# Two convolutional linear-attention residual blocks on 16x16 feature maps

A Trainium2 kernel in raw Bass, and a series of changes to it. Each change is traced through the code, then its result is given.

The kernel runs two attention blocks over 16 images of 128 channels and 16x16 positions, handled as eight pairs, on separate tensor, vector, scalar and pool queues that only semaphores order. Each block applies a group norm, 1x1 products, a convolution through band matrices that the pool builds in the four slots of `tband`, and an attention. Block 0's attention and block 1's front share one pipelined loop of steps, in which block 1's products start at step `FRONT1` = 11 and `n = step - FRONT1`. The eight PSUM banks serve many uses in turn, the `ring_a` to `ring_e` buffers are two deep, and `band_parts` is allocated once `rings` has been released. A count such as `s_gn`, `s_x1` or `s_half` hands each bank or buffer from its last reader to its next writer.

## The inputs

The reference program's inputs, by name, type and shape:

~~~text
x: float32 [16, 128, 16, 16]
L0_conv_g_norm: float32 [128]
L0_conv_q_w1: float32 [128, 128]
L0_conv_q_dw: float32 [128, 1, 3, 3]
L0_conv_k_w1: float32 [128, 128]
L0_conv_k_dw: float32 [128, 1, 3, 3]
L0_conv_v_w1: float32 [128, 128]
L0_conv_v_dw: float32 [128, 1, 3, 3]
L0_conv_out_w: float32 [128, 128]
L0_conv_g_out: float32 [128]
L1_conv_w_qkv: float32 [384, 128]
L1_conv_w_dw: float32 [384, 1, 5, 5]
L1_conv_w_pw: float32 [384, 8, 1, 1]
L1_conv_w_proj: float32 [128, 256]
L1_conv_bn_gamma: float32 [128]
L1_conv_bn_beta: float32 [128]
L1_conv_bn_mean: float32 [128]
L1_conv_bn_var: float32 [128]
~~~

## The kernel

This version passes the check below. Parts that the changes do not touch are left out, as marked.

~~~python
from contextlib import ExitStack
import concourse.bass as bass
from concourse import mybir
F32 = mybir.dt.float32
F32R = mybir.dt.float32r
I32 = mybir.dt.int32
ALU = mybir.AluOpType
ACT = mybir.ActivationFunctionType
AX = mybir.AxisListType
P = 128
C = 128
B, HH, WW = 16, 16, 16
NPOS = HH * WW
PAIRS = B // 2
PC = 2 * NPOS
XL, XH = 4, 4
CG = 8
NG = 3 * C // CG
GT = C // CG
HD0 = 16
HD1 = 8
NH1 = C // HD1
K0, K1 = 3, 5
PITCH0 = WW + K0 // 2
PITCH1 = WW + K1 // 2
PAD = 16
FRONT1 = 11
GN1 = ((0, 2, 8), (2, 5, 11), (5, 8, 14))
TSLOTS = 4
EPS = 1e-5
ATT_EPS = 1e-15
RSQRT_MAGIC = 1597463007.0
NEWTON = 3
def conv_blocks_kernel(nc, x, g_norm, q_w1, q_dw, k_w1, k_dw, v_w1, v_dw, out_w, g_out,
                       w_qkv, w_dw, w_pw, w_proj, bn_gamma, bn_beta, bn_mean, bn_var, out):
    ctx = ExitStack()
    with ctx:
        def sb(name, shape, dt=F32):
            return ctx.enter_context(nc.sbuf_tensor(name, shape, dt))
        def sem(name):
            return ctx.enter_context(nc.semaphore(name))
# ... lines 42 to 90 left out
        dwst0 = cflat[0:CG, W0 + 13 * C:W0 + 13 * C + NG * K0 * K0]
        dwst1 = cflat[0:CG, W0 + 17 * C:W0 + 17 * C + NG * K1 * K1]
        with nc.sbuf_tensor("rings", [P, 5, 2, PC], F32) as rings:
            ring_a, ring_b, ring_c, ring_d, ring_e = (rings[:, n] for n in range(5))
        band_parts = sb("band_parts", [P, TSLOTS, 2, K1 * C], F32R)
        with nc.sbuf_tensor("taps0", [P, NG * K0 * PITCH0], F32) as taps0:
            pass
        cin_parts = sb("cin_parts", [P, TSLOTS, 2, B * HH], F32R)
        bank = [ctx.enter_context(nc.psum_tensor(f"bank{n}", [P, 512], F32)) for n in range(8)]
        gn_sums = bank[0], bank[4], bank[7]
        s_x = [sem(f"x_quarter{n}_loaded") for n in range(4)]
        s_w0 = sem("block0_weights_loaded")
        s_w = sem("other_weights_loaded")
        s_dw = sem("taps_loaded")
        s_zero = sem("tap_rows_zeroed")
        s_z0 = sem("tap_rows0_ready")
        s_z1 = sem("tap_rows1_ready")
        s_t0 = sem("taps0_shifted")
        s_t1 = sem("taps1_shifted")
# ... lines 110 to 169 left out
        block = ctx.enter_context(nc.Block())
        def tile(t, xl):
            return t[:, xl * P:(xl + 1) * P]
        def image(t, b):
            return t.rearrange("p (n y b) -> p n y b", b=2, y=HH)[:, :, :, b]
        def image3(t, b):
            return t.rearrange("p (l h y b) -> p l h y b", l=XL, h=XH, b=2)[:, :, :, :, b]
        def natural(t):
            return t.rearrange("p (y h l) -> p l h y", h=XH, l=XL)
        def head_q(h):
            return cpos[:, 0, :, :, h * HD0:(h + 1) * HD0].rearrange("p i x d -> p (i x) d")
# ... lines 181 to 198 left out
        def _(pool):
            g = nc.gpsimd
            links = [0]
            def link(ins):
                links[0] += 1
                ins.then_inc(s_pool, 1)
                pool.wait_ge(s_pool, links[0])
# ... lines 206 to 209 left out
            def block_diagonal(m, w):
                mw = m[:, :].rearrange("p (n w) -> p n w", w=w)
                link(g.affine_select(out=mw, in_=mw, compare_op=ALU.is_ge, fill=0.0, base=0,
                                     pattern=[[-w, P // w], [0, w]], channel_multiplier=1))
                return g.affine_select(out=mw, in_=mw, compare_op=ALU.is_ge, fill=0.0, base=w - 1,
                                       pattern=[[w, P // w], [0, w]], channel_multiplier=-1)
# ... lines 216 to 244 left out
            with pool.Fori(0, NG // TSLOTS) as it:
                for j in range(TSLOTS):
                    pool.wait_ge(s_grp, it * TSLOTS + (j + 1))
                    src = d0[:, bass.ds(it * TSLOTS + j, 1), :, 0:WW].rearrange("p g k n -> p (g k) n")
                    g.tensor_tensor(out=tband[:, j, 0:K0 * C].rearrange("p (k x o) -> p k x o", k=K0, o=CG),
                                    in0=src.unsqueeze(3).broadcast_to([P, K0, WW, CG]),
                                    in1=mask_c[:, :].unsqueeze(1).unsqueeze(1).broadcast_to([P, K0, WW, CG]),
                                    op=ALU.mult).then_inc(s_tb, 1)
            def mask_v(i, ready):
                for b in range(2):
                    last = g.tensor_scalar(ring_v[:, i % 2, b, :, 0:C], cpos[:, 2, i], mask_b[:, b:b + 1], 1.0,
                                           ALU.mult, ALU.mult)
                last.then_inc(ready, 1)
# ... lines 258 to 269 left out
            for t in range(3):
                with pool.Fori(0, GT // TSLOTS) as it:
                    for j in range(TSLOTS):
                        pool.wait_ge(s_lo, it * TSLOTS + (t * GT + j + 1))
                        src = d1[:, bass.ds(it * TSLOTS + j, 1), t, :, 0:WW].rearrange("p h k n -> p (h k) n")
                        w = pwv[:, bass.ds(it * TSLOTS + j, 1), t, :]
                        g.tensor_tensor(out=tband[:, j, :].rearrange("p (k x o) -> p k x o", k=K1, o=CG),
                                        in0=src.unsqueeze(3).broadcast_to([P, K1, WW, CG]),
                                        in1=w.unsqueeze(1).broadcast_to([P, K1, WW, CG]),
                                        op=ALU.mult).then_inc(s_tb, 1)
            pool.wait_ge(s_ce, 2 + NG)
            for i in range(PAIRS):
                pool.wait_ge(s_kv, PAIRS + i - 1)
                mask_v(i, s_v1)
        @block.scalar
        def _(act):
# ... lines 286 to 306 left out
            a.mul(owt[:, :], bank[0][:, 3 * C:4 * C], 0.5).then_inc(s_wte, 1)
            def normed(n, src, dst):
                act.wait_ge(s_ln, n + 1)
                for xl in range(XL):
                    last = a.activation(tile(dst, xl), tile(src, xl), ACT.Identity,
                                        scale=ln_s[:, n % 2, xl:xl + 1], bias=ln_b[:, n % 2, xl:xl + 1])
                last.then_inc(s_nrm, 1)
            def xg(i):
                if i >= 2:
                    act.wait_ge(s_xgt, i - 1)
                for b in range(2):
                    n = 2 * i + b
                    last = a.activation(image3(ring_a[:, i % 2, :], b), natural(xin[:, n * NPOS:(n + 1) * NPOS]),
                                        ACT.Identity, scale=gn_s[:, n:n + 1], bias=gn_b[:, n:n + 1])
                last.then_inc(s_xg, 1)
            def front_normed(i):
                if i >= 2:
                    act.wait_ge(s_nrm_t, i - 1)
                normed(i, bank[i % 2][:, :], ring_b[:, i % 2, :])
            def xn(i):
                act.wait_ge(s_nrm_t, i + 1)
                if i >= 2:
                    act.wait_ge(s_qkv, 3 * (i - 1))
                a.copy(ring_c[:, i % 2, :], bank[2 + i % 2][:, :]).then_inc(s_xn, 1)
            act.wait_ge(s_gn, 1)
            xg(0)
            for step in range(PAIRS + 2):
                if 0 <= step - 2 < PAIRS:
                    xn(step - 2)
                if step + 1 < PAIRS:
                    if step + 1 == PAIRS // 2:
                        act.wait_ge(s_gn, 2)
                    xg(step + 1)
                if 0 <= step - 1 < PAIRS:
                    front_normed(step - 1)
            act.wait_ge(s_wt, 2)
            a.copy(w1t[:, :], bank[4][:, 0:3 * C])
            a.copy(pw[:, :, :].rearrange("p g c -> p (g c)"), bank[2][:, 0:3 * C])
            a.copy(wpt[:, :, :].rearrange("p t c -> p (t c)"), bank[3][:, 0:2 * C]).then_inc(s_wte, 1)
            for h in range(C // HD0):
                for b in range(2):
                    last = a.copy(image3(xres[:, h, :], b), natural(xin[:, (2 * h + b) * NPOS:(2 * h + b + 1) * NPOS]))
                last.then_inc(s_xp, 1)
                act.wait_ge(s_qs, h + 1)
                a.activation(head_q(h), head_q(h), ACT.Exp).then_inc(s_qe, 1)
            def k_exp(i):
                act.wait_ge(s_kn, i + 1)
                if i >= 2:
                    act.wait_ge(s_kt, i - 1)
                for b in range(2):
                    n = 2 * i + b
                    last = a.activation(image(ring_a[:, i % 2, :], b), image(bank[0][:, :], b), ACT.Exp,
                                        bias=kneg[:, n:n + 1], accum_out=ksum[:, n:n + 1])
                last.then_inc(s_ke, 1)
            def q_out(i):
                if i >= 2:
                    act.wait_ge(s_o, i - 1)
                a.copy(ring_b[:, i % 2, :], bank[1][:, :]).then_inc(s_qc, 1)
            def k_out(i):
                act.wait_ge(s_kt, i + 1)
                if i >= 2:
                    act.wait_ge(s_cx, i - 1)
                a.copy(ring_c[:, i % 2, :], bank[2][:, :]).then_inc(s_kp, 1)
            def tanh(i):
                act.wait_ge(s_o, i + 1)
                if i >= 2:
                    act.wait_ge(s_pr, i - 1)
                a.activation(ring_d[:, i % 2, :], bank[4][:, :], ACT.Tanh, scale=0.5).then_inc(s_th, 1)
            def z_normed(i):
                if i >= 2:
                    act.wait_ge(s_zt, i - 1)
                normed(PAIRS + i, bank[5 + i % 2][:, :], ring_e[:, i % 2, :])
            def xg1(i):
                act.wait_ge(s_gn, 3 + [i < i1 for i0, i1, _ in GN1].index(True))
                act.wait_ge(s_kt, PAIRS) if i < 2 else act.wait_ge(s_qkv, 3 * PAIRS + 3 * (i - 1))
                for b in range(2):
                    n = 2 * i + b
                    last = a.activation(image(ring_a[:, i % 2, :], b), image(xres[:, i, :], b),
                                        ACT.Identity, scale=gn_s[:, n:n + 1], bias=gn_b[:, n:n + 1])
                last.then_inc(s_xg1, 1)
            def front1(i):
                act.wait_ge(s_cin, 3 * PAIRS + 3 * i + 1)
                act.wait_ge(s_o, PAIRS) if i < 2 else act.wait_ge(s_qt1, i - 1)
                a.activation(ring_b[:, i % 2, :], bank[0][:, :], ACT.Relu).then_inc(s_q1, 1)
                act.wait_ge(s_cin, 3 * PAIRS + 3 * i + 2)
                act.wait_ge(s_cx, PAIRS) if i < 2 else act.wait_ge(s_kv, i - 1)
                a.activation(ring_c[:, i % 2, :], bank[1][:, :], ACT.Relu).then_inc(s_k1, 1)
                act.wait_ge(s_cin, 3 * PAIRS + 3 * i + 3)
                for b in range(2):
                    last = a.activation(ring_v[:, i % 2, b, :, 0:C],
                                        bank[2][:, :].rearrange("p (x c) -> p x c", x=XL),
                                        ACT.Copy, scale=mask_b[:, b:b + 1])
                last.then_inc(s_v1, 1)
            def q_out1(n):
                act.wait_ge(s_qt1, n + 1)
                act.wait_ge(s_pr, PAIRS) if n < 2 else act.wait_ge(s_num, n - 1)
                a.activation(ring_d[:, n % 2, :].rearrange("p (b n y) -> p b n y", b=2, y=HH),
                             bank[3][:, :].rearrange("p (n y b) -> p b n y", b=2, y=HH),
                             ACT.Copy if n < PAIRS else ACT.Relu).then_inc(s_qc1, 1)
            def half_out(i):
                act.wait_ge(s_ot, i + 1)
                a.copy(half0[:, i, :], bank[7][:, :]).then_inc(s_half, 1)
            for step in range(FRONT1 + PAIRS + 4):
                if 0 <= step - 3 < PAIRS:
                    tanh(step - 3)
                if 0 <= step - 1 < PAIRS:
                    q_out(step - 1)
                if 0 <= step - 5 < PAIRS:
                    z_normed(step - 5)
                if 0 <= step - 1 < PAIRS:
                    k_out(step - 1)
                if step < PAIRS:
                    k_exp(step)
                n = step - FRONT1
                if 0 <= n - 1 < PAIRS:
                    q_out1(n - 1)
                if 0 <= n - 4 < PAIRS:
                    half_out(n - 4)
                if 0 <= n < PAIRS:
                    front1(n)
                if 0 <= n + 1 < PAIRS:
                    xg1(n + 1)
            act.wait_ge(s_num, PAIRS)
            act.wait_ge(s_ot, PAIRS)
            for g in range(NG):
                if g >= TSLOTS:
                    act.wait_ge(s_grp, NG + g + 1)
                a.copy(cin_parts[:, g % TSLOTS, 0, :], cin[:, g, :])
                act.wait_ge(s_tb, NG + g + 1)
                a.copy(band_parts[:, g % TSLOTS, 0, :], tband[:, g % TSLOTS, :]).then_inc(s_hi, 1)
            def k_relu(i):
                act.wait_ge(s_kv, PAIRS + i - 1)
                a.activation(ring_c[:, i % 2, :], cpos[:, 1, i].rearrange("p x c -> p (x c)"),
                             ACT.Relu).then_inc(s_k1, 1)
            def half1_out(i):
                act.wait_ge(s_ot, PAIRS + i + 1)
                if i >= 2:
                    act.wait_ge(s_fin, i - 1)
                a.copy(ring_a[:, i % 2, :], bank[7][:, :]).then_inc(s_half, 1)
            def y_out(i):
                act.wait_ge(s_y, i + 1)
                if i >= 2:
                    act.wait_ge(s_out[i % 2], 16 * (i // 2))
                for b in range(2):
                    last = a.copy(natural(ring_b[:, i % 2, b * NPOS:(b + 1) * NPOS]), image3(xres[:, i, :], b))
                last.then_inc(s_yp, 1)
# ... lines 453 to 462 left out
        def _(dve):
            v = nc.vector
            links = [0]
            def link(ins, meanwhile=None):
                links[0] += 1
                n = links[0]
                ins.then_inc(s_chain, 1)
                if meanwhile:
                    meanwhile.pop(0)()
                dve.wait_ge(s_chain, n)
            def rsqrt(dst, var, n, work=None):
                w, y, t = newt[:, 0, 0:n], newt[:, 1, 0:n], newt[:, 2, 0:n]
                link(v.tensor_scalar(w, var, EPS, None, ALU.add), work)
                link(v.tensor_scalar(y.bitcast(I32), w.bitcast(I32), -0.5, RSQRT_MAGIC, ALU.mult, ALU.add), work)
                for k in range(NEWTON):
                    link(v.tensor_tensor(t, y, y, ALU.mult), work)
                    link(v.scalar_tensor_tensor(out=t, in0=t, scalar=-0.5, in1=w, op0=ALU.mult, op1=ALU.mult), work)
                    link(v.scalar_tensor_tensor(out=y if k < NEWTON - 1 else dst, in0=t, scalar=1.5, in1=y,
                                                op0=ALU.add, op1=ALU.mult), work)
            def tap_rows():
                dve.wait_ge(s_dw, 16 * 4)
                for n, (zrow, st, ks, pitch, ready) in enumerate(((zrow0, dwst0, K0, PITCH0, s_z0),
                                                                  (zrow1, dwst1, K1, PITCH1, s_z1))):
                    dve.wait_ge(s_zero, n + 1)
                    rows = zrow[:, PAD:PAD + NG * ks * pitch].rearrange("c (r n) -> c r n", n=pitch)
                    v.tensor_copy(rows[:, :, 0:ks],
                                  st.rearrange("c (r k) -> c r k", k=ks)[:, :, ::-1]).then_inc(ready, 1)
            def small_masks():
                v.tensor_reduce(mask_c[:, :], ident[:, :].rearrange("p (j o) -> p o j", o=CG), op=ALU.add, axis=AX.X)
                link(v.tensor_reduce(mask_b[:, :], ident[:, :].rearrange("p (h y b) -> p b h y", h=XH, b=2),
                                     op=ALU.add, axis=AX.XY))
                for s in range(2):
                    for xl in range(XL):
                        last = v.tensor_copy(ring_v[:, s, :, xl, C], mask_b[:, :])
                last.then_inc(s_mask, 1)
            def fold_batchnorm():
                dve.wait_ge(s_w, 16 * 8)
                for t in range(3):
                    v.tensor_copy(pwrep[:, t], pwst[:, t, :].unsqueeze(1).broadcast_to([P, WW, CG]))
                rsqrt(bn_inv[:, :], vecs[:, 5:6], 1)
                link(v.tensor_tensor(bn_bias[:, :], bn_inv[:, :], vecs[:, 2:3], ALU.mult))
                v.tensor_scalar(wproj, wproj, bn_bias[:, :], None, ALU.mult).then_inc(s_bnw, 1)
                link(v.tensor_tensor(bn_inv[:, :], bn_bias[:, :], vecs[:, 4:5], ALU.mult))
                v.tensor_tensor(bn_bias[:, :], vecs[:, 3:4], bn_inv[:, :], ALU.subtract)
            def gn_aggregate(c, b0, n):
                for b in range(b0, b0 + n):
                    last = v.bn_aggr(gmv[:, b, :], gstats[:, b, :])
                last.then_inc(s_gnv, 1)
            def gn_variance(c, b0, n, ps):
                m, d = gtmp[:, 0, 0:n], gtmp[:, 1, 0:n]
                dve.wait_ge(s_gnp, 2 * c + 1)
                dve.wait_ge(s_gnv, 2 * c + 1)
                link(v.tensor_copy(m, ps[:, 0:n]))
                link(v.tensor_tensor(d, gmv[:, b0:b0 + n, 0], m, ALU.subtract))
                link(v.tensor_tensor(d, d, d, ALU.mult))
                v.tensor_tensor(gmv[:, b0:b0 + n, 1], gmv[:, b0:b0 + n, 1], d, ALU.add).then_inc(s_gnv, 1)
            def gn_scale(c, b0, n, ps):
                dve.wait_ge(s_gnp, 2 * c + 2)
                link(v.tensor_copy(gtmp[:, 2, 0:n], ps[:, B:B + n]))
                rsqrt(gn_s[:, b0:b0 + n], gtmp[:, 2, 0:n], n)
                v.scalar_tensor_tensor(out=gn_b[:, b0:b0 + n], in0=gtmp[:, 0, 0:n], scalar=-1.0,
                                       in1=gn_s[:, b0:b0 + n], op0=ALU.mult, op1=ALU.mult).then_inc(s_gn, 1)
            def moments(n, src, work):
                if n >= 1:
                    dve.wait_ge(s_lmv, n)
                for xl in range(XL):
                    last = v.bn_stats(lstats[:, xl, :], tile(src, xl))
                link(last, work)
                if n >= 2:
                    dve.wait_ge(s_ln, n - 1)
                for xl in range(XL):
                    last = v.bn_aggr(lmv[:, n % 2, xl, :], lstats[:, xl, :])
                last.then_inc(s_lmv, 1)
            def conv_in(t, i, ps):
                v.transpose(cin[:, t * GT:(t + 1) * GT, 32 * i:32 * i + 32],
                            ps[:, :].rearrange("p (x g c) -> p g x c", x=XL, c=CG)).then_inc(s_cin, 1)
            def x_stats(b0, b1):
                for b in range(b0, b1):
                    if b % 4 == 0:
                        dve.wait_ge(s_x[b // 4], 16)
                    last = v.bn_stats(gstats[:, b, :], xin[:, b * NPOS:(b + 1) * NPOS])
                return last
# ... lines 545 to 549 left out
            for step in range(PAIRS + 3):
                work = []
                if 0 <= step - 3 < PAIRS:
                    def unit(t, i=step - 3):
                        u = 3 * i + t
                        dve.wait_ge(s_qkv, u + 1)
                        conv_in(t, i, bank[4 + u % 4])
                    work = [lambda t=t: unit(t) for t in range(3)]
                if step < PAIRS:
                    dve.wait_ge(s_xgt, step + 1)
                    moments(step, bank[step % 2][:, :], work)
                for left in work:
                    left()
                if step == 0:
                    link(x_stats(3 * B // 4, B))
                    gn_aggregate(1, B // 2, B // 2)
                if step == 1:
                    gn_variance(1, B // 2, B // 2, bank[7])
                if step == 2:
# ... lines 569 to 576 left out
            def conv_out(n):
                dve.wait_ge(s_grp, TSLOTS + 2 * (n + 1))
                for j in range(2):
                    t, g = divmod((2 * n + j) % NG, GT)
                    last = v.transpose(cpos[:, t, :, :, g * CG:(g + 1) * CG],
                                       bank[n % 2][:, j * B * HH:(j + 1) * B * HH])
                last.then_inc(s_ce, 1)
            def over_head(t):
                return t[:, :].unsqueeze(2).broadcast_to([P, PAIRS * XL, HD0])
            def q_shift(h):
                dve.wait_ge(s_ce, 2 + h + 1)
                if h:
                    dve.wait_ge(s_qs, h)
                link(v.tensor_reduce(qmax[:, :], head_q(h), op=ALU.max, axis=AX.X))
                v.tensor_tensor(head_q(h), head_q(h), over_head(qmax), ALU.subtract).then_inc(s_qs, 1)
            def q_scale(h):
                dve.wait_ge(s_qe, h + 1)
                if h:
                    dve.wait_ge(s_qn, h)
                link(v.tensor_reduce(qsum[:, :], head_q(h), op=ALU.add, axis=AX.X))
                link(v.reciprocal(qsum[:, :], qsum[:, :]))
                v.tensor_tensor(head_q(h), head_q(h), over_head(qsum), ALU.mult).then_inc(s_qn, 1)
# ... lines 599 to 607 left out
            def k_max(i):
                dve.wait_ge(s_kq, i + 1)
                v.tensor_reduce(kneg[:, 2 * i:2 * i + 2],
                                bank[0][:, :].rearrange("p (n y b) -> p b n y", b=2, y=HH),
                                op=ALU.max, axis=AX.XY, negate=True).then_inc(s_kn, 1)
            def ctx_mask(i):
                dve.wait_ge(s_ke, i + 1)
                link(v.reciprocal(krec[:, 2 * i:2 * i + 2], ksum[:, 2 * i:2 * i + 2]))
                dve.wait_ge(s_cx, i + 1)
                if i >= 2:
                    dve.wait_ge(s_o, i - 1)
                for b in range(2):
                    last = v.scalar_tensor_tensor(
                        out=ctxm[:, i % 2, b, 0:C], in0=bank[3][:, b * C:(b + 1) * C],
                        scalar=krec[:, 2 * i + b:2 * i + b + 1], in1=mask16[:, :], op0=ALU.mult, op1=ALU.mult)
                last.then_inc(s_cm, 1)
            def silu(i):
                dve.wait_ge(s_th, i + 1)
                v.scalar_tensor_tensor(out=ring_d[:, i % 2, :], in0=ring_d[:, i % 2, :], scalar=1.0,
                                       in1=bank[4][:, :], op0=ALU.add, op1=ALU.mult).then_inc(s_sl, 1)
            def x1(i):
                dve.wait_ge(s_zt, i + 1)
                dve.wait_ge(s_xp, i + 1)
                v.scalar_tensor_tensor(out=xres[:, i, :], in0=bank[7][:, :], scalar=vecs[:, 1:2],
                                       in1=xres[:, i, :], op0=ALU.mult, op1=ALU.add).then_inc(s_x1, 1)
            def x1_stats(i):
                dve.wait_ge(s_x1, i + 1)
                for b in range(2):
                    last = v.bn_stats(gstats[:, 2 * i + b, :], image(xres[:, i, :], b))
                for c, (i0, i1, _) in enumerate(GN1):
                    if i == i1 - 1:
                        link(last)
                        gn_aggregate(2 + c, 2 * i0, 2 * (i1 - i0))
            def kv_mask(n):
                dve.wait_ge(s_kv, n + 1)
                dve.wait_ge(s_o, PAIRS) if n < 2 else dve.wait_ge(s_num, n - 1)
                for b in range(2):
                    o = b * (C + 1)
                    v.tensor_tensor(ctxm[:, n % 2, b, 0:C], bank[4][:, o:o + C], mask8[:, :], ALU.mult)
                    last = v.tensor_scalar(ctxm[:, n % 2, b, C:C + NH1],
                                           mask8[:, :].rearrange("p (h d) -> p h d", d=HD1)[:, :, 0],
                                           bank[4][:, o + C:o + C + 1], None, ALU.mult)
                last.then_inc(s_kvm, 1)
            def attn_div(n):
                dve.wait_ge(s_num, n + 1)
                dve.wait_ge(s_zt, PAIRS) if n < 2 else dve.wait_ge(s_ot, n - 1)
                s = n % 2
                tiles = [bank[5 + b][:, 0:2 * (C + NH1)].rearrange("p (j c) -> p j c", j=2) for b in range(2)]
                for b in range(2):
                    last = v.tensor_scalar(den[:, s, b, :, :], tiles[b][:, :, C:C + NH1], ATT_EPS, None, ALU.add)
                link(last)
                dv = den[:, s, :, :, :].rearrange("p b j h -> p (b j h)")
                link(v.reciprocal(dv, dv))
                for b in range(2):
                    last = v.tensor_tensor(
                        ring_e[:, s, 2 * b * C:2 * (b + 1) * C].rearrange("p (j h d) -> p j h d", j=2, d=HD1),
                        tiles[b][:, :, 0:C].rearrange("p j (h d) -> p j h d", d=HD1),
                        den[:, s, b, :, :].unsqueeze(3).broadcast_to([P, 2, NH1, HD1]), ALU.mult)
                last.then_inc(s_div, 1)
            for step in range(FRONT1 + PAIRS + 3):
                work = []
                n = step - FRONT1
                if 0 <= step - 6 < PAIRS:
                    work.append(lambda: x1(step - 6))
                for c, (i0, i1, at) in enumerate(GN1):
                    if step == at + 1:
                        gn_scale(2 + c, 2 * i0, 2 * (i1 - i0), gn_sums[c])
                if 0 <= step - 4 < PAIRS:
                    dve.wait_ge(s_pr, step - 4 + 1)
                    moments(PAIRS + step - 4, bank[5 + step % 2][:, :], work)
                for left in work:
                    left()
                if 0 <= step - 3 < PAIRS:
                    silu(step - 3)
                if 0 <= step - 2 < PAIRS:
                    ctx_mask(step - 2)
                if 0 <= step - 6 < PAIRS:
                    x1_stats(step - 6)
                if step < PAIRS:
                    k_max(step)
                if 0 <= n - 3 < PAIRS:
                    attn_div(n - 3)
                if 0 <= n - 2 < PAIRS:
                    kv_mask(n - 2)
                for c, (i0, i1, at) in enumerate(GN1):
                    if step == at:
                        gn_variance(2 + c, 2 * i0, 2 * (i1 - i0), gn_sums[c])
                if 0 <= n < PAIRS:
                    for t in range(3):
                        dve.wait_ge(s_qkv, 3 * PAIRS + 3 * n + t + 1)
                        conv_in(t, n, bank[t])
            def low_parts(g):
                if g >= TSLOTS:
                    dve.wait_ge(s_grp, NG + g + 1)
                dve.wait_ge(s_hi, g + 1)
                for part, whole in ((cin_parts, cin[:, g, :]), (band_parts, tband[:, g % TSLOTS, :])):
                    last = v.tensor_tensor(part[:, g % TSLOTS, 1, :], whole,
                                           part[:, g % TSLOTS, 0, :].bitcast(F32), ALU.subtract)
                last.then_inc(s_lo, 1)
            dve.sem_inc(s_lo, TSLOTS)
            for g in range(3):
                low_parts(g)
            for n in range(NG // 2, NG):
                for g in (2 * (n - NG // 2) + 3, 2 * (n - NG // 2) + 4):
                    if g < NG:
                        low_parts(g)
                conv_out(n)
            def y(i):
                dve.wait_ge(s_fin, i + 1)
                for b in range(2):
                    r = image(xres[:, i, :], b)
                    last = v.scalar_tensor_tensor(
                        out=r, in0=bank[2][:, b * NPOS:(b + 1) * NPOS].rearrange("p (n y) -> p n y", y=HH),
                        scalar=bn_bias[:, :], in1=r, op0=ALU.add, op1=ALU.add)
                last.then_inc(s_y, 1)
# ... lines 723 to 730 left out
        def _(pe):
            t_ = nc.tensor
            def transposes(dst, src):
                for xl in range(XL):
                    last = t_.transpose(tile(dst, xl), src(xl), ident[:, :])
                return last
            def product(dst, stationary, moving, start=True, stop=True):
                return t_.matmul(dst, stationary, moving, start=start, stop=stop, skip_group_check=True)
            def gn_mean(c, k, b0, n, ps):
                pe.wait_ge(s_gnv, 2 * c + k + 1)
                product(ps[:, B * k:B * k + n], mean4[:, :], gmv[:, b0:b0 + n, k]).then_inc(s_gnp, 1)
            pe.wait_ge(s_const, 1)
            for k in range(2):
# ... lines 744 to 750 left out
            for step in range(PAIRS + 3):
                if step < PAIRS:
                    i = step
                    pe.wait_ge(s_xg, i + 1)
                    if i >= 2:
                        pe.wait_ge(s_nrm, i - 1)
                    transposes(bank[i % 2], lambda xl: tile(ring_a[:, i % 2, :], xl)).then_inc(s_xgt, 1)
                if 0 <= step - 2 < PAIRS:
                    i = step - 2
                    pe.wait_ge(s_nrm, i + 1)
                    if i >= 2:
                        pe.wait_ge(s_xn, i - 1)
                    transposes(bank[2 + i % 2], lambda xl: tile(ring_b[:, i % 2, :], xl)).then_inc(s_nrm_t, 1)
                if 0 <= step - 3 < PAIRS:
                    i = step - 3
                    pe.wait_ge(s_xn, i + 1)
                    for t in range(3):
                        u = 3 * i + t
                        if u >= 4:
                            pe.wait_ge(s_cin, u - 3)
                        if u == 3:
                            pe.wait_ge(s_gn, 2)
                        for xl in range(XL):
                            last = product(tile(bank[4 + u % 4], xl), tile(ring_c[:, i % 2, :], xl),
# ... lines 775 to 782 left out
            pe.wait_ge(s_w, 16 * 8)
            pe.wait_ge(s_cin, 3 * PAIRS)
            for n in range(3):
                t_.transpose(tile(bank[4], n), wst[4 + n], ident[:, :])
# ... lines 787 to 808 left out
            pe.wait_ge(s_nrm, PAIRS)
            pe.wait_ge(s_cin, 3 * PAIRS)
            conv(0, K0)
            def conv_in_parts():
                order = [K1 // 2] + [k for k in range(K1) if k != K1 // 2]
                with pe.Fori(0, NG // TSLOTS) as it:
                    for j in range(TSLOTS):
# ... lines 816 to 818 left out
                        for q_band, q_in in ((0, 0), (0, 1), (1, 0)):
                            if (q_band, q_in) == (0, 0):
                                pe.wait_ge(s_hi, it * TSLOTS + (j + 1))
                            elif q_in:
                                pe.wait_ge(s_lo, it * TSLOTS + (TSLOTS + j + 1))
                            src = cin_parts[:, j, q_in, :].rearrange("p (i n) -> p i n", i=PAIRS)
                            for k in order:
                                dy = k - K1 // 2
                                lo, hi = max(0, -dy), min(HH, HH - dy)
                                last = product(dst[:, :, 2 * lo:2 * hi],
# ... lines 829 to 831 left out
                                               stop=q_band == 1 and k == order[-1])
                        last.then_inc(s_grp, 1)
            def kq_transpose(i):
                if i == 0:
                    pe.wait_ge(s_ce, 2 + NG // 2)
                    pe.wait_ge(s_qn, C // HD0)
                else:
                    pe.wait_ge(s_ke, i)
                    pe.wait_ge(s_qc, i)
                transposes(bank[0], lambda xl: cpos[:, 1, i, xl])
                transposes(bank[1], lambda xl: cpos[:, 0, i, xl]).then_inc(s_kq, 1)
            def k_back(i):
                pe.wait_ge(s_ke, i + 1)
                if i >= 1:
                    pe.wait_ge(s_kp, i)
                transposes(bank[2], lambda xl: tile(ring_a[:, i % 2, :], xl)).then_inc(s_kt, 1)
            def context(i):
                pe.wait_ge(s_kp, i + 1)
                pe.wait_ge(s_vm, i + 1)
                if i >= 1:
                    pe.wait_ge(s_cm, i)
                for xl in range(XL):
                    last = product(bank[3][:, 0:2 * C], tile(ring_c[:, i % 2, :], xl), ring_v[:, i % 2, :, xl, 0:C],
                                   start=xl == 0, stop=xl == XL - 1)
                last.then_inc(s_cx, 1)
            def attend(i):
                pe.wait_ge(s_cm, i + 1)
                pe.wait_ge(s_qc, i + 1)
                if i >= 1:
                    pe.wait_ge(s_sl, i)
                for b in range(2):
                    last = product(image(bank[4][:, :], b), ctxm[:, i % 2, b, 0:C], image(ring_b[:, i % 2, :], b))
                last.then_inc(s_o, 1)
            def project(i):
                pe.wait_ge(s_sl, i + 1)
                if i >= 2:
                    pe.wait_ge(s_nrm, PAIRS + i - 1)
                for xl in range(XL):
                    last = product(tile(bank[5 + i % 2], xl), tile(ring_d[:, i % 2, :], xl), owt[:, :])
                last.then_inc(s_pr, 1)
            def z_transpose(i):
                pe.wait_ge(s_nrm, PAIRS + i + 1)
                if i >= 1:
                    pe.wait_ge(s_x1, i)
                transposes(bank[7], lambda xl: tile(ring_e[:, i % 2, :], xl)).then_inc(s_zt, 1)
            pe.wait_ge(s_wte, 2)
            def qkv1(i):
                pe.wait_ge(s_xg1, i + 1)
                w = w1t[:, :].rearrange("p (h t e) -> p t h e", t=3, e=HD1)
                for t, (free, free0) in enumerate(((s_q1, s_qc), (s_k1, s_kp), (s_v1, s_kp))):
                    if i == 0:
                        pe.wait_ge(s_ke, PAIRS)
                        pe.wait_ge(free0, PAIRS)
                    else:
                        pe.wait_ge(free, i)
                    for xl in range(XL):
                        last = product(tile(bank[t], xl), tile(ring_a[:, i % 2, :], xl), w[:, t])
                    last.then_inc(s_qkv, 1)
            def q_transpose1(n, src):
                if n == 0:
                    pe.wait_ge(s_cm, PAIRS)
                else:
                    pe.wait_ge(s_qc1, n)
                transposes(bank[3], src).then_inc(s_qt1, 1)
            def kv_product(n):
                pe.wait_ge(s_k1, n + 1)
                pe.wait_ge(s_v1, n + 1)
                if n == 0:
                    pe.wait_ge(s_gn, 4)
                else:
                    pe.wait_ge(s_kvm, n)
                for xl in range(XL):
                    last = product(bank[4][:, 0:2 * (C + 1)], tile(ring_c[:, n % 2, :], xl), ring_v[:, n % 2, :, xl, :],
                                   start=xl == 0, stop=xl == XL - 1)
                last.then_inc(s_kv, 1)
            def attend1(n):
                pe.wait_ge(s_kvm, n + 1)
                pe.wait_ge(s_qc1, n + 1)
                if n == 0:
                    pe.wait_ge(s_nrm, 2 * PAIRS)
                else:
                    pe.wait_ge(s_div, n)
                for b in range(2):
                    for j in range(2):
                        last = product(bank[5 + b][:, j * (C + NH1):(j + 1) * (C + NH1)],
                                       tile(ring_d[:, n % 2, :], 2 * b + j), ctxm[:, n % 2, b, :])
                last.then_inc(s_num, 1)
            def o_transpose(n):
                pe.wait_ge(s_div, n + 1)
                if n == 0:
                    pe.wait_ge(s_gn, 5)
                else:
                    pe.wait_ge(s_half, n)
                transposes(bank[7], lambda xl: tile(ring_e[:, n % 2, :], xl)).then_inc(s_ot, 1)
            for step in range(FRONT1 + PAIRS + 4):
                n = step - FRONT1
                for c, (i0, i1, at) in enumerate(GN1):
                    if step == at + 1:
                        gn_mean(2 + c, 1, 2 * i0, 2 * (i1 - i0), gn_sums[c])
                if 0 <= step - 6 < PAIRS:
                    z_transpose(step - 6)
                if 0 <= step - 4 < PAIRS:
                    project(step - 4)
                if 0 <= step - 3 < PAIRS:
                    attend(step - 3)
                if 0 <= step - 2 < PAIRS:
                    context(step - 2)
                if 0 <= step - 1 < PAIRS:
                    k_back(step - 1)
                if step < PAIRS:
                    kq_transpose(step)
                for c, (i0, i1, at) in enumerate(GN1):
                    if step == at:
                        pe.wait_ge((s_ke, s_sl, s_x1)[c], PAIRS)
                        gn_mean(2 + c, 0, 2 * i0, 2 * (i1 - i0), gn_sums[c])
                if 0 <= n - 3 < PAIRS:
                    attend1(n - 3)
                if 0 <= n - 2 < PAIRS:
                    kv_product(n - 2)
                if 0 <= n - 1 < PAIRS:
                    pe.wait_ge(s_q1, n)
                    q_transpose1(n - 1, lambda xl: tile(ring_b[:, (n - 1) % 2, :], xl))
                if 0 <= n - 4 < PAIRS:
                    o_transpose(n - 4)
                if 0 <= n < PAIRS:
                    qkv1(n)
            pe.wait_ge(s_v1, PAIRS)
            conv_in_parts()
            def final(i):
                pe.wait_ge(s_half, PAIRS + i + 1)
                if i >= 1:
                    pe.wait_ge(s_y, i)
                product(bank[2][:, :], wpt[:, 0, :], half0[:, i, :], stop=False)
                product(bank[2][:, :], wpt[:, 1, :], ring_a[:, i % 2, :], start=False).then_inc(s_fin, 1)
# ... lines 966 to 976 left out
_INS = ["x", "L0_conv_g_norm", "L0_conv_q_w1", "L0_conv_q_dw", "L0_conv_k_w1", "L0_conv_k_dw", "L0_conv_v_w1",
        "L0_conv_v_dw", "L0_conv_out_w", "L0_conv_g_out", "L1_conv_w_qkv", "L1_conv_w_dw", "L1_conv_w_pw",
        "L1_conv_w_proj", "L1_conv_bn_gamma", "L1_conv_bn_beta", "L1_conv_bn_mean", "L1_conv_bn_var"]
def kernel(**inputs):
# ... lines 981 to 986 left out
    for name in _INS:
        a = _np.ascontiguousarray(inputs[name])
        arrays[f"in_{name}_dram"] = a
        args.append(nc.dram_tensor(f"in_{name}_dram", a.shape, _mybir.dt.from_np(a.dtype), kind="ExternalInput").ap())
    shape = inputs["x"].shape
    args.append(nc.dram_tensor("out_dram", shape, _mybir.dt.float32, kind="ExternalOutput").ap())
# ... lines 993 to 996 left out
~~~

## The check

Each version is built for the chip and then run in the instruction-level simulator with its race detector on. The run must end, and the outputs must be finite and agree with the reference within bounds. A version can fail by a data race (a PSUM bank conflict among them), a semaphore race, a deadlock, NaN or inf, wrong values, a read of memory that it has not written, or a refusal by the build. The simulator fills memory that was never written with NaN and refuses most reads of bytes that still belong to an earlier tile.

## Change 1, to the kernel above

~~~diff
--- before.py
+++ after.py
@@ -25,6 +25,7 @@
 PITCH1 = WW + K1 // 2
 PAD = 16
 FRONT1 = 11
+EARLY = 2
 GN1 = ((0, 2, 8), (2, 5, 11), (5, 8, 14))
 TSLOTS = 4
 EPS = 1e-5
@@ -331,12 +332,12 @@
             act.wait_ge(s_gn, 1)
             xg(0)
             for step in range(PAIRS + 2):
-                if 0 <= step - 2 < PAIRS:
-                    xn(step - 2)
                 if step + 1 < PAIRS:
                     if step + 1 == PAIRS // 2:
                         act.wait_ge(s_gn, 2)
                     xg(step + 1)
+                if 0 <= step - 2 < PAIRS:
+                    xn(step - 2)
                 if 0 <= step - 1 < PAIRS:
                     front_normed(step - 1)
             act.wait_ge(s_wt, 2)
@@ -406,6 +407,15 @@
             def half_out(i):
                 act.wait_ge(s_ot, i + 1)
                 a.copy(half0[:, i, :], bank[7][:, :]).then_inc(s_half, 1)
+            def high_parts(g):
+                if g < TSLOTS:
+                    act.wait_ge((s_qt1, s_kv, s_num, s_ot)[g], PAIRS)
+                else:
+                    act.wait_ge(s_grp, NG + g + 1)
+                act.wait_ge(s_cin, 6 * PAIRS)
+                a.copy(cin_parts[:, g % TSLOTS, 0, :], cin[:, g, :])
+                act.wait_ge(s_tb, NG + g + 1)
+                a.copy(band_parts[:, g % TSLOTS, 0, :], tband[:, g % TSLOTS, :]).then_inc(s_hi, 1)
             for step in range(FRONT1 + PAIRS + 4):
                 if 0 <= step - 3 < PAIRS:
                     tanh(step - 3)
@@ -516,17 +526,21 @@
                 link(v.tensor_tensor(d, gmv[:, b0:b0 + n, 0], m, ALU.subtract))
                 link(v.tensor_tensor(d, d, d, ALU.mult))
                 v.tensor_tensor(gmv[:, b0:b0 + n, 1], gmv[:, b0:b0 + n, 1], d, ALU.add).then_inc(s_gnv, 1)
-            def gn_scale(c, b0, n, ps):
+            def gn_scale(c, b0, n, ps, work=None):
                 dve.wait_ge(s_gnp, 2 * c + 2)
                 link(v.tensor_copy(gtmp[:, 2, 0:n], ps[:, B:B + n]))
-                rsqrt(gn_s[:, b0:b0 + n], gtmp[:, 2, 0:n], n)
+                rsqrt(gn_s[:, b0:b0 + n], gtmp[:, 2, 0:n], n, work)
                 v.scalar_tensor_tensor(out=gn_b[:, b0:b0 + n], in0=gtmp[:, 0, 0:n], scalar=-1.0,
                                        in1=gn_s[:, b0:b0 + n], op0=ALU.mult, op1=ALU.mult).then_inc(s_gn, 1)
-            def moments(n, src, work):
-                if n >= 1:
-                    dve.wait_ge(s_lmv, n)
-                for xl in range(XL):
-                    last = v.bn_stats(lstats[:, xl, :], tile(src, xl))
+            def tile_stats(n, src, xl):
+                if xl == 0:
+                    if n >= 1:
+                        dve.wait_ge(s_lmv, n)
+                    dve.wait_ge(s_xgt, n + 1) if n < PAIRS else dve.wait_ge(s_pr, n - PAIRS + 1)
+                return v.bn_stats(lstats[:, xl, :], tile(src, xl))
+            def moments(n, src, work, begun=0):
+                for xl in range(begun, XL):
+                    last = tile_stats(n, src, xl)
                 link(last, work)
                 if n >= 2:
                     dve.wait_ge(s_ln, n - 1)
@@ -556,7 +570,6 @@
                         conv_in(t, i, bank[4 + u % 4])
                     work = [lambda t=t: unit(t) for t in range(3)]
                 if step < PAIRS:
-                    dve.wait_ge(s_xgt, step + 1)
                     moments(step, bank[step % 2][:, :], work)
                 for left in work:
                     left()
@@ -664,17 +677,22 @@
                         tiles[b][:, :, 0:C].rearrange("p j (h d) -> p j h d", d=HD1),
                         den[:, s, b, :, :].unsqueeze(3).broadcast_to([P, 2, NH1, HD1]), ALU.mult)
                 last.then_inc(s_div, 1)
+            dve.sem_inc(s_lo, TSLOTS)
             for step in range(FRONT1 + PAIRS + 3):
                 work = []
                 n = step - FRONT1
                 if 0 <= step - 6 < PAIRS:
                     work.append(lambda: x1(step - 6))
+                begun = 0
                 for c, (i0, i1, at) in enumerate(GN1):
-                    if step == at + 1:
-                        gn_scale(2 + c, 2 * i0, 2 * (i1 - i0), gn_sums[c])
+                    if step == at + 1 + (c == 0):
+                        if 0 <= step - 4 < PAIRS:
+                            begun = XL - 1
+                            work[0:0] = [lambda xl=xl: tile_stats(PAIRS + step - 4, bank[5 + step % 2][:, :], xl)
+                                         for xl in range(begun)]
+                        gn_scale(2 + c, 2 * i0, 2 * (i1 - i0), gn_sums[c], work)
                 if 0 <= step - 4 < PAIRS:
-                    dve.wait_ge(s_pr, step - 4 + 1)
-                    moments(PAIRS + step - 4, bank[5 + step % 2][:, :], work)
+                    moments(PAIRS + step - 4, bank[5 + step % 2][:, :], work, begun)
                 for left in work:
                     left()
                 if 0 <= step - 3 < PAIRS:
@@ -704,7 +722,6 @@
                     last = v.tensor_tensor(part[:, g % TSLOTS, 1, :], whole,
                                            part[:, g % TSLOTS, 0, :].bitcast(F32), ALU.subtract)
                 last.then_inc(s_lo, 1)
-            dve.sem_inc(s_lo, TSLOTS)
             for g in range(3):
                 low_parts(g)
             for n in range(NG // 2, NG):
@@ -926,7 +943,7 @@
             for step in range(FRONT1 + PAIRS + 4):
                 n = step - FRONT1
                 for c, (i0, i1, at) in enumerate(GN1):
-                    if step == at + 1:
+                    if c and step == at + 1:
                         gn_mean(2 + c, 1, 2 * i0, 2 * (i1 - i0), gn_sums[c])
                 if 0 <= step - 6 < PAIRS:
                     z_transpose(step - 6)
@@ -951,6 +968,8 @@
                 if 0 <= n - 1 < PAIRS:
                     pe.wait_ge(s_q1, n)
                     q_transpose1(n - 1, lambda xl: tile(ring_b[:, (n - 1) % 2, :], xl))
+                if step == GN1[0][2] + 1:
+                    gn_mean(2, 1, 0, 2 * GN1[0][1], gn_sums[0])
                 if 0 <= n - 4 < PAIRS:
                     o_transpose(n - 4)
                 if 0 <= n < PAIRS:
~~~

The change adds an uncalled `high_parts`, runs `xg` before `xn`, interleaves `tile_stats` and `x1` with `gn_scale`, delays the first group's second `gn_mean` and `gn_scale`, and raises `s_lo` earlier. Two things are to be checked: whether all block 0 reads of `tband` have ended when `s_lo` is raised, and whether each interleaved `tile_stats` follows its `project` and the previous `bn_aggr` of `lstats`.

`conv_out(n)` waits for `s_grp` at `TSLOTS + 2 * (n + 1)`. `kq_transpose(0)` needs `s_ce` at `2 + NG // 2`, 26; the vector queue's attention loop has no `conv_out`, and the closing loop starts at 24. So `conv_out(23)`, with its wait for 52, lies ahead of the moved `dve.sem_inc(s_lo, TSLOTS)`. 52 is the grant of 4 plus all 48 block 0 groups, so every `tband` slot is free. The pool's fifth block 1 write waits for `s_lo` at 5, which `low_parts(0)` gives.

`tile_stats` is interleaved only in vector step 10, with n = 14; at steps 12 and 15 `step - 4` is out of range. `rsqrt` has 2 + 3 * 3 = 11 links, enough to pop three `tile_stats` and `x1(4)` in order. The first waits for `s_lmv` at 14, the `bn_aggr` of n = 13, and `s_pr` at 7, `project(6)` into `bank[5]`. The others follow on a strict FIFO. `project(6)` needs `s_sl` at 7 from step 9, and tensor step 9 supplies `s_gnp` at 6.

Verdict: it passes the check.

Result: the version passed the check.

## Change 2, on top of change 1

This one passes the check and is taken as given; a later change starts from it.

~~~diff
--- before.py
+++ after.py
@@ -436,14 +436,10 @@
                     front1(n)
                 if 0 <= n + 1 < PAIRS:
                     xg1(n + 1)
-            act.wait_ge(s_num, PAIRS)
-            act.wait_ge(s_ot, PAIRS)
-            for g in range(NG):
-                if g >= TSLOTS:
-                    act.wait_ge(s_grp, NG + g + 1)
-                a.copy(cin_parts[:, g % TSLOTS, 0, :], cin[:, g, :])
-                act.wait_ge(s_tb, NG + g + 1)
-                a.copy(band_parts[:, g % TSLOTS, 0, :], tband[:, g % TSLOTS, :]).then_inc(s_hi, 1)
+                if 0 <= n - PAIRS - 1 < EARLY:
+                    high_parts(n - PAIRS - 1)
+            for g in range(EARLY, NG):
+                high_parts(g)
             def k_relu(i):
                 act.wait_ge(s_kv, PAIRS + i - 1)
                 a.activation(ring_c[:, i % 2, :], cpos[:, 1, i].rearrange("p x c -> p (x c)"),
@@ -943,7 +939,7 @@
             for step in range(FRONT1 + PAIRS + 4):
                 n = step - FRONT1
                 for c, (i0, i1, at) in enumerate(GN1):
-                    if c and step == at + 1:
+                    if step == at + 1:
                         gn_mean(2 + c, 1, 2 * i0, 2 * (i1 - i0), gn_sums[c])
                 if 0 <= step - 6 < PAIRS:
                     z_transpose(step - 6)
@@ -968,8 +964,6 @@
                 if 0 <= n - 1 < PAIRS:
                     pe.wait_ge(s_q1, n)
                     q_transpose1(n - 1, lambda xl: tile(ring_b[:, (n - 1) % 2, :], xl))
-                if step == GN1[0][2] + 1:
-                    gn_mean(2, 1, 0, 2 * GN1[0][1], gn_sums[0])
                 if 0 <= n - 4 < PAIRS:
                     o_transpose(n - 4)
                 if 0 <= n < PAIRS:
~~~

## Change 3, to the kernel above

~~~diff
--- before.py
+++ after.py
@@ -25,7 +25,6 @@
 PITCH1 = WW + K1 // 2
 PAD = 16
 FRONT1 = 11
-GN1 = ((0, 2, 8), (2, 5, 11), (5, 8, 14))
 TSLOTS = 4
 EPS = 1e-5
 ATT_EPS = 1e-15
@@ -97,7 +96,7 @@
             pass
         cin_parts = sb("cin_parts", [P, TSLOTS, 2, B * HH], F32R)
         bank = [ctx.enter_context(nc.psum_tensor(f"bank{n}", [P, 512], F32)) for n in range(8)]
-        gn_sums = bank[0], bank[4], bank[7]
+        gn_sums = bank[3][:, 2 * C:4 * C], bank[7]
         s_x = [sem(f"x_quarter{n}_loaded") for n in range(4)]
         s_w0 = sem("block0_weights_loaded")
         s_w = sem("other_weights_loaded")
@@ -377,7 +376,7 @@
                     act.wait_ge(s_zt, i - 1)
                 normed(PAIRS + i, bank[5 + i % 2][:, :], ring_e[:, i % 2, :])
             def xg1(i):
-                act.wait_ge(s_gn, 3 + [i < i1 for i0, i1, _ in GN1].index(True))
+                act.wait_ge(s_gn, 3 + i // (PAIRS // 2))
                 act.wait_ge(s_kt, PAIRS) if i < 2 else act.wait_ge(s_qkv, 3 * PAIRS + 3 * (i - 1))
                 for b in range(2):
                     n = 2 * i + b
@@ -418,13 +417,15 @@
                 if step < PAIRS:
                     k_exp(step)
                 n = step - FRONT1
+                if 0 <= n - 4 < PAIRS:
+                    half_out(n - 4)
                 if 0 <= n - 1 < PAIRS:
                     q_out1(n - 1)
-                if 0 <= n - 4 < PAIRS:
-                    half_out(n - 4)
+                if 0 <= n + 1 < PAIRS and n + 1 != PAIRS // 2:
+                    xg1(n + 1)
                 if 0 <= n < PAIRS:
                     front1(n)
-                if 0 <= n + 1 < PAIRS:
+                if n + 1 == PAIRS // 2:
                     xg1(n + 1)
             act.wait_ge(s_num, PAIRS)
             act.wait_ge(s_ot, PAIRS)
@@ -634,10 +635,9 @@
                 dve.wait_ge(s_x1, i + 1)
                 for b in range(2):
                     last = v.bn_stats(gstats[:, 2 * i + b, :], image(xres[:, i, :], b))
-                for c, (i0, i1, _) in enumerate(GN1):
-                    if i == i1 - 1:
-                        link(last)
-                        gn_aggregate(2 + c, 2 * i0, 2 * (i1 - i0))
+                if i % (PAIRS // 2) == PAIRS // 2 - 1:
+                    link(last)
+                    gn_aggregate(2 + 2 * i // B, 2 * i + 2 - B // 2, B // 2)
             def kv_mask(n):
                 dve.wait_ge(s_kv, n + 1)
                 dve.wait_ge(s_o, PAIRS) if n < 2 else dve.wait_ge(s_num, n - 1)
@@ -669,9 +669,10 @@
                 n = step - FRONT1
                 if 0 <= step - 6 < PAIRS:
                     work.append(lambda: x1(step - 6))
-                for c, (i0, i1, at) in enumerate(GN1):
-                    if step == at + 1:
-                        gn_scale(2 + c, 2 * i0, 2 * (i1 - i0), gn_sums[c])
+                if step == FRONT1 - 1:
+                    gn_variance(2, 0, B // 2, gn_sums[0])
+                if n == PAIRS // 2 - 1:
+                    gn_variance(3, B // 2, B // 2, gn_sums[1])
                 if 0 <= step - 4 < PAIRS:
                     dve.wait_ge(s_pr, step - 4 + 1)
                     moments(PAIRS + step - 4, bank[5 + step % 2][:, :], work)
@@ -689,9 +690,10 @@
                     attn_div(n - 3)
                 if 0 <= n - 2 < PAIRS:
                     kv_mask(n - 2)
-                for c, (i0, i1, at) in enumerate(GN1):
-                    if step == at:
-                        gn_variance(2 + c, 2 * i0, 2 * (i1 - i0), gn_sums[c])
+                if step == FRONT1 - 1:
+                    gn_scale(2, 0, B // 2, gn_sums[0])
+                if n == PAIRS // 2 - 1:
+                    gn_scale(3, B // 2, B // 2, gn_sums[1])
                 if 0 <= n < PAIRS:
                     for t in range(3):
                         dve.wait_ge(s_qkv, 3 * PAIRS + 3 * n + t + 1)
@@ -890,6 +892,7 @@
             def q_transpose1(n, src):
                 if n == 0:
                     pe.wait_ge(s_cm, PAIRS)
+                    pe.wait_ge(s_gn, 3)
                 else:
                     pe.wait_ge(s_qc1, n)
                 transposes(bank[3], src).then_inc(s_qt1, 1)
@@ -897,7 +900,7 @@
                 pe.wait_ge(s_k1, n + 1)
                 pe.wait_ge(s_v1, n + 1)
                 if n == 0:
-                    pe.wait_ge(s_gn, 4)
+                    pe.wait_ge(s_sl, PAIRS)
                 else:
                     pe.wait_ge(s_kvm, n)
                 for xl in range(XL):
@@ -919,15 +922,17 @@
             def o_transpose(n):
                 pe.wait_ge(s_div, n + 1)
                 if n == 0:
-                    pe.wait_ge(s_gn, 5)
+                    pe.wait_ge(s_gn, 4)
                 else:
                     pe.wait_ge(s_half, n)
                 transposes(bank[7], lambda xl: tile(ring_e[:, n % 2, :], xl)).then_inc(s_ot, 1)
             for step in range(FRONT1 + PAIRS + 4):
                 n = step - FRONT1
-                for c, (i0, i1, at) in enumerate(GN1):
-                    if step == at + 1:
-                        gn_mean(2 + c, 1, 2 * i0, 2 * (i1 - i0), gn_sums[c])
+                if step == FRONT1 - 1:
+                    gn_mean(2, 0, 0, B // 2, gn_sums[0])
+                if n == PAIRS // 2 - 1:
+                    pe.wait_ge(s_x1, PAIRS)
+                    gn_mean(3, 0, B // 2, B // 2, gn_sums[1])
                 if 0 <= step - 6 < PAIRS:
                     z_transpose(step - 6)
                 if 0 <= step - 4 < PAIRS:
@@ -940,19 +945,19 @@
                     k_back(step - 1)
                 if step < PAIRS:
                     kq_transpose(step)
-                for c, (i0, i1, at) in enumerate(GN1):
-                    if step == at:
-                        pe.wait_ge((s_ke, s_sl, s_x1)[c], PAIRS)
-                        gn_mean(2 + c, 0, 2 * i0, 2 * (i1 - i0), gn_sums[c])
+                if step == FRONT1 - 1:
+                    gn_mean(2, 1, 0, B // 2, gn_sums[0])
+                if 0 <= n - 4 < PAIRS:
+                    o_transpose(n - 4)
                 if 0 <= n - 3 < PAIRS:
                     attend1(n - 3)
                 if 0 <= n - 2 < PAIRS:
                     kv_product(n - 2)
+                if n == PAIRS // 2 - 1:
+                    gn_mean(3, 1, B // 2, B // 2, gn_sums[1])
                 if 0 <= n - 1 < PAIRS:
                     pe.wait_ge(s_q1, n)
                     q_transpose1(n - 1, lambda xl: tile(ring_b[:, (n - 1) % 2, :], xl))
-                if 0 <= n - 4 < PAIRS:
-                    o_transpose(n - 4)
                 if 0 <= n < PAIRS:
                     qkv1(n)
             pe.wait_ge(s_v1, PAIRS)
~~~

The change splits the second block's group norm into two halves instead of three groups, with sums in `bank[3]` columns and `bank[7]`, and reorders work on three queues around it. Two things are to be checked: whether `gn_scale` has read the `bank[3]` and `bank[7]` sums before `q_transpose1` and `o_transpose` overwrite them, and whether the reordered `gn_mean`, `gn_variance`, `gn_scale`, `xg1` and `half_out` waits form no cycle.

The first `gn_mean` into `bank[3]` waits for `s_gnv` at 5, from `x1_stats(3)`, which follows `ctx_mask(7)`, that bank's last reader, on the vector queue's strict FIFO. `gn_scale` reads the sums in vector step 10 and raises `s_gn` to 3, which `q_transpose1(0)` awaits in tensor step 12. The `bank[7]` sums are read in vector step 14, raising `s_gn` to 4, which `o_transpose(0)` awaits in step 15. Both overwrites come after the reads.

In step 10 `gn_variance` needs only the first `gn_mean`. `moments`, `x1(4)` and `silu(7)` need `project(6)`, `z_transpose(4)` and, through `tanh(7)`, `attend(7)`, all issued ahead of the second `gn_mean`. `gn_scale` follows, and `xg1(0)` stands behind `tanh(7)`. In step 14 `attend1(0)` and `kv_product(1)` likewise precede the second `gn_mean`, as `attn_div(0)` and `kv_mask(1)` precede `gn_scale`. `xg1(4)` ends the scalar step, and `qkv1(3)` needs only `xg1(3)` and `front1(2)` of scalar step 13. `half_out(n - 4)` needs `o_transpose(n - 4)`, which needs the previous step's `half_out`. No circle closes.

Verdict: it passes the check.

Result: the version passed the check.

## Change 4, on top of change 2

~~~diff
--- before.py
+++ after.py
@@ -332,6 +332,8 @@
             act.wait_ge(s_gn, 1)
             xg(0)
             for step in range(PAIRS + 2):
+                if 0 <= step - 2 < PAIRS:
+                    xn(step - 2)
                 if step + 1 < PAIRS:
                     if step + 1 == PAIRS // 2:
                         act.wait_ge(s_gn, 2)
@@ -939,7 +941,7 @@
             for step in range(FRONT1 + PAIRS + 4):
                 n = step - FRONT1
                 for c, (i0, i1, at) in enumerate(GN1):
-                    if step == at + 1:
+                    if c and step == at + 1:
                         gn_mean(2 + c, 1, 2 * i0, 2 * (i1 - i0), gn_sums[c])
                 if 0 <= step - 6 < PAIRS:
                     z_transpose(step - 6)
@@ -964,6 +966,8 @@
                 if 0 <= n - 1 < PAIRS:
                     pe.wait_ge(s_q1, n)
                     q_transpose1(n - 1, lambda xl: tile(ring_b[:, (n - 1) % 2, :], xl))
+                if step == GN1[0][2] + 1:
+                    gn_mean(2, 1, 0, 2 * GN1[0][1], gn_sums[0])
                 if 0 <= n - 4 < PAIRS:
                     o_transpose(n - 4)
                 if 0 <= n < PAIRS:
~~~

The change adds a call of `xn(step - 2)` before `xg` in the scalar queue's first loop and issues the first group's second `gn_mean` after `q_transpose1`. Two things are to be checked: whether every `s_xn` value the tensor queue waits for matches the `ring_c` slot and bank it then uses, and whether that `gn_mean` raises `s_gnp` for `gn_scale` while `bank[0]` stays unclaimed.

In scalar steps 2 to 9 `xn(step - 2)` now stands both ahead of the place of `xg(step + 1)` and behind it, where the version it starts from already has it. `s_xn` so rises twice per pair. Pair 7's products in tensor step 10 wait for 8, a count that the second `xn(3)` already gives, and their `s_cin` waits do not follow `xn(7)`; they can read `ring_c` buffer 1 with pair 5 in it. The moved `gn_mean` holds: in tensor step 9 it raises `s_gnp` to 6 for vector step 10, and `qkv1(0)` takes `bank[0]` only behind `s_xg1`, hence `s_gn` at 3.

An earlier break comes in scalar step 2. Both `xn(0)` calls copy `bank[2]` into `ring_c` buffer 0 and wait only for `s_nrm_t` at 1, since `i >= 2` is false. Between them `xg(3)` waits for `s_xgt` at 2, which does not follow the first copy. The race detector has two unordered writes. These two store identical bytes; pair 7's early products could give wrong values.

Verdict: it fails with a data race.

Result: the version failed with a data race.

~~~text
RaceCondition: Single-core race (core 0)
WRITE(rings) without proper synchronization with prior op WRITE(rings) which is Activation instruction #31, but this WRITE is only synchronized with Activation instructions through #30.
Prior Instruction I-1058 : ACT TensorCopy wait:S[a_normed_transposed]>=1 out=[dt.float32@rings_set+2048:[[5120, 128], [1, 512]]] in=[dt.float32@bank2_set:[[512, 128], [1, 512]]]  update:S[a_xn_ready]++1
Current Instruction I-1063 : ACT TensorCopy wait:S[a_normed_transposed]>=1 out=[dt.float32@rings_set+2048:[[5120, 128], [1, 512]]] in=[dt.float32@bank2_set:[[512, 128], [1, 512]]]  update:S[a_xn_ready]++1
~~~
